# A change to a kernel

A Trainium2 kernel in raw Bass. Each change is traced through the code before it is run; then its result is given, and at the end why.

## The inputs

The reference program's inputs, by name, type and shape:

~~~text
x: float32 [384, 1024]
src: int32 [6528]
dst: int32 [6528]
edge_type_5: int32 [6528]
L0_gnn_edge_type_weights: float32 [4]
L0_gnn_wq: float32 [1024, 1024]
L0_gnn_bq: float32 [1024]
L0_gnn_wk: float32 [1024, 1024]
L0_gnn_bk: float32 [1024]
L0_gnn_wv: float32 [1024, 1024]
L0_gnn_bv: float32 [1024]
L0_gnn_wiq: float32 [1024, 1024]
L0_gnn_biq: float32 [1024]
L0_gnn_wik: float32 [1024, 1024]
L0_gnn_bik: float32 [1024]
L0_gnn_wiv: float32 [1024, 1024]
L0_gnn_biv: float32 [1024]
L0_gnn_wo: float32 [1024, 1024]
L0_gnn_bo: float32 [1024]
L0_ffn_clip_x: float32 [1]
L0_ffn_clip_down: float32 [1]
L0_ffn_w_gate: float32 [352, 1024]
L0_ffn_w_up: float32 [352, 1024]
L0_ffn_w_down: float32 [1024, 352]
~~~

## The kernel

This version passes the check below. Parts that the changes do not touch are left out, as marked.

~~~python
from contextlib import ExitStack
import concourse.bass as bass
from concourse import mybir
F32 = mybir.dt.float32
F32R = mybir.dt.float32r
BF16 = mybir.dt.bfloat16
F16 = mybir.dt.float16
I32 = mybir.dt.int32
ALU = mybir.AluOpType
ACT = mybir.ActivationFunctionType
X_AXIS = mybir.AxisListType.X
AXES = (X_AXIS, mybir.AxisListType.XY)
P = 128
N = 384
NT = N // P
C = 1024
KT = C // P
D = 64
HC = C // 2
E = 6528
EC = 56
GROUPS = 13
LISTS = 3
PER_LIST = E // P // LISTS
I_F = 352
I_TILES = [(0, P), (P, P), (2 * P, I_F - 2 * P)]
IT = len(I_TILES)
RING = 4
STAGE = 2
PIECES = [slice(q * C // 4, (q + 1) * C // 4) for q in range(4)]
CV, CIV, CQ, CK, CPAIR, CO = 0, 8, 16, 24, 32, 48
CHUNKS = 56
BACK = 30
AHEAD = 2
MAGIC = 1.5 * 2.0 ** 23
HALF = 1536.0
HALF_BITS = 0x6600
NO_EDGE = -1e30
QMAX = 127.0
LN_EPS = 1e-5
SCALE = 1.0 / D ** 0.5
BIAS_V, BIAS_Q, BIAS_K, BIAS_IQ, BIAS_IK, BIAS_IV = (KT * i for i in range(6))
def gnn_ffn(nc, x, weights, biases, bias_o, edge_cols, edge_rows, edge_w, clips,
            w_gate_up, w_down, codes, out):
    with ExitStack() as ctx:
        def sb(name, shape, dt):
            return ctx.enter_context(nc.sbuf_tensor(name, shape, dt))
        def sem(name):
            return ctx.enter_context(nc.semaphore(name))
        X = sb("X", [P, NT, C], F32)
        XT = [sb(f"XT{i}", [P, KT, N], F32R) for i in range(2)]
        AT = [sb(f"AT{i}", [P, KT, N], F32R) for i in range(2)]
        QT = [sb(f"QT{i}", [P, KT, N], F32R) for i in range(2)]
        V2 = sb("V2", [P, NT, C], F32)
        stage = sb("stage", [P, STAGE, C], F32)
        ring = [sb(f"ring{i}", [P, RING, C], F32R) for i in range(2)]
        scratch = sb("scratch", [P, 3 * NT * N], F32)
        PT = [[sb(f"PT{h}{i}", [P, NT, N], F32R) for i in range(2)] for h in range(2)]
        Q2 = [[sb(f"Q2{b}{i}", [P, N], F32R) for i in range(2)] for b in range(2)]
        K2 = [sb(f"K2{i}", [P, N], F32R) for i in range(2)]
        ROWS = [slice(h * D, h * D + D) for h in range(2)]
        VA = [sb(f"VA{h}", [P, NT, P], F32R) for h in range(2)]
        guT = sb("guT", [P, KT, 2 * I_F], BF16)
        wdT = sb("wdT", [P, IT, C], BF16)
        ident = sb("ident", [P, P], F32)
# ... lines 66 to 69 left out
        bias = sb("bias", [P, 6 * KT], F32)
# ... lines 71 to 80 left out
        diag = sb("diag", [P, P], F32)
        ew = sb("ew", [P, 8, 4], F32)
        clip = sb("clip", [P, 4, 2], F32)
        stats = sb("stats", [P, NT, 2, 6], F32)
        mv = sb("mv", [P, NT, 2], F32)
        rs = sb("rs", [P, 6, NT], F32)
        smx = sb("smx", [P, 4, 2 * NT], F32)
        wsc = sb("wsc", [P, 2, 4], F32)
        kinds = sb("kinds", [P, 4], F32)
        dsc = sb("dsc", [P, KT], F32)
        gmx = sb("gmx", [P, 13], F32)
        nmean = sb("nmean", [P, NT], F32)
        PS = ctx.enter_context(nc.psum_tensor("PS", [P, 8, HC], F32))
        PROJ, TPOSE, OUT = 0, 2, 1
        def score_bank(p, h, m):
            return 2 + h * NT + m if p < 7 else 2 + (2 * m + h) % 4
        def turn_bank(p, h, m):
            return 2 + h * NT + m if p < 7 else 2 + (h * NT + m) % 4
        INNER_V = ((7, 6, 5), (0, 1, 4))
        KEYS = 4
# ... lines 101 to 104 left out
        FFN_BUF = (2, 0, 1, 2, 0, 1, 0, 1)
        FFN_LANDED = (32, 32, 32, 48, 64, 64, 96, 80)
        SM = [scratch[:, h * NT * N:(h + 1) * NT * N].rearrange("p (t n) -> p t n", t=NT) for h in range(2)]
        mask = scratch[:, 2 * NT * N:3 * NT * N].rearrange("p (t n) -> p t n", t=NT)
        bo_bc = scratch[:, C + I_F:2 * C + I_F]
# ... lines 110 to 118 left out
                                                      for j in range(KT - NT)]
        blank = scratch[:, 3 * C:3 * C + N].rearrange("p (a n) -> p a n", a=1)
        gu_ps = PS[:, 2, :].bitcast(F16).rearrange("p (k i) -> p k i", k=KT)
        dn_ps = PS[:, 3, :].bitcast(F16)[:, 0:IT * P].rearrange("p (i o) -> p i o", i=IT)
        WO, GATE, UP, DOWN, RED = ((0, 6), (7, 4), (5, 2)), (2, 5, 1), (0, 7, 3), ((6, 2, 5, 1), (4, 0, 7, 3)), (5, 4)
        TURNED = ((1, 0, 7), (3, 6, 4))
        def wo_chunk(c):
            if c < RING:
                return [ring[i][:, c, :] for i in range(2)]
            area, at_c = (QT, (c - RING) * C) if c < 7 else (AT, 0)
            return [area[i][:, :, :].rearrange("p k n -> p (k n)")[:, at_c:at_c + C] for i in range(2)]
        def turned(hf, m):
            return PS[:, TURNED[hf][m], :].rearrange("p (k n) -> p k n", k=4)
        stage_in = [sem(f"stage_in{i}") for i in range(STAGE)]
        w_high = sem("w_high")
        w_low = sem("w_low")
        w_used = sem("w_used")
        x_in = [sem(f"x_in{i}") for i in range(NT)]
        edges_in = sem("edges_in")
        small_in = sem("small_in")
        bc_in = sem("bc_in")
        bo_added = sem("bo_added")
        consts = sem("consts")
        dve_chain = sem("dve_chain")
        act_chain = sem("act_chain")
        var_ready = sem("var_ready")
        root_ready = sem("root_ready")
        y_ready = sem("y_ready")
        t_full = sem("t_full")
        t_high = sem("t_high")
        t_low = sem("t_low")
        proj_high = sem("proj_high")
# ... lines 151 to 203 left out
            def __init__(self, eng, s):
                self.eng, self.sem, self.n = eng, s, 0
            def link(self, ins):
                ins.then_inc(self.sem, 1)
                self.n = self.n + 1
            def join(self):
                self.eng.wait_ge(self.sem, self.n)
            def step(self, ins):
                self.link(ins)
                self.join()
# ... lines 214 to 216 left out
            def load(c, slot):
                sp.dma_start(stage[:, slot, :], weights[bass.ds(c, 1), :, :].rearrange("c p n -> p (c n)")
                             ).then_inc(stage_in[slot], 16)
            def load_ffn(s, turned):
                if turned:
                    sp.wait_ge(ffn_full, turned)
                i, j = s // 4, s % 4
                buf = FFN_BUF[s]
                if j < IT:
                    sp.dma_start(gu_in[buf], w_gate_up[IT * i + j:IT * i + j + 1, :, :].rearrange(
                        "s p (b n) -> p (s b) n", b=2)).then_inc(ffn_in[buf], 16)
                sp.dma_start(dn_in[buf], w_down[s:s + 1, :, :].rearrange("s p n -> p (s n)")
                             ).then_inc(ffn_in[buf], 16)
# ... lines 230 to 233 left out
            def chunks(first, last):
                with sp.Fori(first // 2, last // 2) as i:
                    for j in range(2):
                        sp.wait_ge(w_low, 2 * i + (j - 1))
                        load(2 * i + j, j)
            def next_chunk(c):
                sp.wait_ge(w_low, c - 1)
                load(c, c % STAGE)
# ... lines 242 to 274 left out
        def _(pool):
# ... lines 276 to 303 left out
            SRC, DST, KEY, TYP, NEG, VAL = range(6)
# ... lines 305 to 318 left out
            ins.then_inc(cols_ready, 1)
            def low(c, slot):
                pool.wait_ge(w_high, c + 1)
                for piece in PIECES:
                    ins = pool.tensor_tensor(ring[1][:, slot, piece], stage[:, slot % STAGE, piece],
                                             ring[0][:, slot, piece].bitcast(F32), ALU.subtract)
                ins.then_inc(w_low, 1)
            for c in range(CIV + 2):
                low(c, c % RING)
            pool.wait_ge(place_ready, 1)
            for i in range(PER_LIST):
                for b in range(LISTS):
                    t = b * PER_LIST + i
                    if i:
# ... lines 333 to 341 left out
            for b, area in enumerate((SM[0], SM[1], mask)):
                pool.wait_ge(scattered[b], 16 * PER_LIST)
                pool.dma_start(area, codes[b].rearrange("(m p n) -> p m n", m=NT, p=P)).then_inc(code_back, 16)
            pool.wait_ge(w_low, BACK)
            for c in range(BACK, CPAIR + 4):
                low(c, c % RING)
            def spare_low(c):
                pool.wait_ge(w_high, c + 1)
                high, low_part = wo_chunk(c - CO)
                pool.tensor_tensor(low_part, stage[:, c % STAGE, :], high.bitcast(F32), ALU.subtract).then_inc(w_low, 1)
            def pair_v(u):
                for h, r in enumerate(ROWS):
                    if u:
                        pool.wait_ge(o_full, 2 * u + h - 1)
                    pool.tensor_copy(VA[h][:, :, r], V2[:, :, u * P + h * D:u * P + h * D + D]).then_inc(vp_high, 1)
                    pool.wait_ge(vp_high, 2 * u + h + 1)
                    pool.sem_inc(vp_seen, 1)
                    pool.tensor_tensor(VA[h][:, :, ROWS[1 - h]], V2[:, :, u * P + h * D:u * P + h * D + D],
                                       VA[h][:, :, r].bitcast(F32), ALU.subtract).then_inc(vp_low, 1)
            pair_v(0)
            for c in range(CPAIR + 4, 40):
# ... lines 363 to 375 left out
        def _(act):
            chain = Chain(act, act_chain)
            act.dma_start(edges[:, :, :], edge_cols).then_inc(edges_in, 16)
            act.dma_start(erow[:, :], edge_rows).then_inc(edges_in, 16)
            act.dma_start(bias[:, :], biases).then_inc(small_in, 16)
            act.dma_start(ew[:, 0, :], edge_w.rearrange("(a n) -> a n", a=1).to_broadcast([P, 4])
                          ).then_inc(small_in, 16)
# ... lines 383 to 385 left out
            chain.step(act.activation(rs[:, 4, :], kinds[:, 0:NT], ACT.Sqrt))
            def high(c2, c, slot):
                act.wait_ge(stage_in[slot % STAGE], 16 * (c2 + 1))
                act.wait_ge(w_used, c + 1)
                act.activation(ring[0][:, slot, :], stage[:, slot % STAGE, :], ACT.Copy).then_inc(w_high, 1)
            def spare_high(c):
                act.wait_ge(stage_in[c % STAGE], 16 * (c // 2 + 1))
                act.wait_ge(w_used, RING + (CO if c == CHUNKS - 1 else CO - 1))
                act.activation(wo_chunk(c - CO)[0], stage[:, c % STAGE, :], ACT.Copy).then_inc(w_high, 1)
            def t_take(tau, bank, dst):
                act.wait_ge(t_full, tau + 1)
                act.activation(dst, PS[:, bank, 0:N], ACT.Copy).then_inc(t_high, 1)
            for m in range(NT):
                act.wait_ge(var_ready, m + 1)
                act.activation(rs[:, 1, m:m + 1], rs[:, 0, m:m + 1], ACT.Sqrt).then_inc(root_ready, 1)
                if m < AHEAD:
                    high(0, m, m)
                if m == 1:
                    act.dma_start(bo_bc, bias_o.rearrange("(a n) -> a n", a=1).to_broadcast([P, C])
                                  ).then_inc(bc_in, 16)
            for k in range(KT):
                t_take(k, k, XT[0][:, k, :])
            def early(dst, chunk0, bias0):
                with act.Fori(0, 2) as i:
                    for j in range(4):
                        high(2 * i + ((chunk0 + AHEAD + j) // 2), 4 * i + (chunk0 + AHEAD + j), (j + AHEAD) % RING)
                        act.wait_ge(w_used, 4 * i + (RING + chunk0 + j + 1))
                        act.activation(dst[0][:, bass.ds(4 * i + j, 1), :].rearrange("p k n -> p (k n)"),
                                       PS[:, PROJ + j % 2, 0:N], ACT.Identity,
                                       bias=bias[:, bass.ds(4 * i + (bias0 + j), 1)]).then_inc(proj_high, 1)
            act.wait_ge(small_in, 3 * 16)
            def ffn_take(s):
                i, j = s // 4, s % 4
                act.wait_ge(ffn_full, s + 1)
                if j < IT:
                    i0, iw = I_TILES[j]
                    act.activation(guT[:, :, I_F * i + i0:I_F * i + i0 + iw], gu_ps[:, :, 0:iw], ACT.Identity,
                                   bias=minus[:, 0:1])
                cs, last = slice(s * P, (s + 1) * P), I_TILES[2][1]
                act.activation(wdT[:, 0:2, cs], dn_ps[:, 0:2, :], ACT.Identity, bias=minus[:, 0:1])
                act.activation(wdT[0:last, 2, cs], dn_ps[0:last, 2, :], ACT.Identity, bias=minus[0:last, 0:1]
                               ).then_inc(ffn_evac, 1)
            for s in range(8):
                high((s + AHEAD) // 2, s + AHEAD, (s + AHEAD) % RING)
                if s == 7:
                    ffn_take(0)
                act.wait_ge(w_used, RING + s + 1)
                act.activation(AT[0][:, s, :], PS[:, PROJ + s % 2, 0:N], ACT.Identity,
                               bias=bias[:, BIAS_V + s:BIAS_V + s + 1]).then_inc(proj_high, 1)
            for s in range(8):
                high((s + CIV + AHEAD) // 2, s + CIV + AHEAD, (s + AHEAD) % RING)
                if s < 7:
                    ffn_take(s + 1)
                if s % 4 == 3:
                    act.wait_ge(ffn_full, (4, 8)[s // 4])
                    for m in range(NT):
                        if m < NT - 1:
                            act.wait_ge(iv_full, 2 * (s // 4) + m + 1)
                        else:
                            act.wait_ge(w_used, RING + CIV + s + 1)
                        act.activation(V2[:, m, s // 4 * HC:(s // 4 + 1) * HC], PS[:, INNER_V[s // 4][m], :], ACT.Copy
                                       ).then_inc(acc_free, 1)
            chain.step(act.activation(ew[:, 1, :], ew[:, 0, :], ACT.Abs))
            chain.step(act.activation(ew[:, 2, :], ew[:, 1, :], ACT.Exp, scale=-1.0))
            act.activation(ew[:, 3, :], ew[:, 2, :], ACT.Ln, bias=1.0).then_inc(soft_in, 1)
            act.activation(clip[:, 1, :], clip[:, 0, :], ACT.Exp, scale=-1.0).then_inc(soft_in, 1)
            early(QT, CQ, BIAS_Q)
            early(AT, CK, BIAS_K)
            def q_high(t):
                act.wait_ge(w_used, 2 * t + (RING + CPAIR + 1))
                act.activation(Q2[t % 2][0][:, :], PS[:, PROJ, 0:N], ACT.Identity,
                               bias=bias[:, BIAS_IQ + t:BIAS_IQ + t + 1]).then_inc(proj_high, 1)
            def k_high(t):
                act.wait_ge(w_used, 2 * t + (RING + CPAIR + 2))
                act.activation(K2[0][:, :], PS[:, PROJ + (t < 2), 0:N], ACT.Identity,
                               bias=bias[:, BIAS_IK + t:BIAS_IK + t + 1]).then_inc(proj_high, 1)
            def exps(p, h):
                act.wait_ge(greatest_in, 2 * p + h + 1)
                for m in range(NT):
                    ins = act.activation(SM[h][:, m, :], SM[h][:, m, :], ACT.Exp, scale=-1.0,
                                         bias=smx[:, 0, h * NT + m:h * NT + m + 1],
                                         accum_out=smx[:, 2, h * NT + m:h * NT + m + 1])
                ins.then_inc(exp_done, 1)
            def o_take(u, h):
                r = slice(h * D, h * D + D)
                act.wait_ge(o_full, 2 * u + h + 1)
                act.activation(XT[0][r, u, :], PS[r, OUT, 0:N], ACT.Identity,
                               bias=bias[r, BIAS_IV + u:BIAS_IV + u + 1]).then_inc(o_high, 1)
            def probs_high(u, h):
                for m in range(NT):
                    t_take(6 * u + (KT + h * NT + m), turn_bank(u, h, m), PT[h][0][:, m, :])
            def pair_high(c):
                high(c // 2, c, c % RING)
# ... lines 479 to 521 left out
            spare_high(54)
            o_take(7, 0)
            spare_high(55)
            o_take(7, 1)
            chain.step(act.activation(rs[:, 4, :], kinds[:, 0:NT], ACT.Sqrt))
            for m in range(NT):
                act.wait_ge(var_ready, NT + m + 1)
                act.activation(rs[:, 1, m:m + 1], rs[:, 0, m:m + 1], ACT.Sqrt).then_inc(root_ready, 1)
                if m < NT - 1:
                    act.activation(V2[:, m, :], X[:, m, :], ACT.Identity, bias=nmean[:, m:m + 1]).then_inc(centred, 1)
                    act.wait_ge(centred, m + 1)
                    act.wait_ge(red_t, m + 1)
                    act.activation(V2[:, m, :], V2[:, m, :], ACT.Copy, scale=rs[:, 2, m:m + 1]).then_inc(y_scaled, 1)
            chain.step(act.activation(rs[:, 4, :], kinds[:, 0:NT], ACT.Silu))
            act.wait_ge(x_scaled, 1)
# ... lines 537 to 542 left out
            for i, (_, iw) in enumerate(I_TILES):
                act.wait_ge(gu_full, 2 * i + 1)
                act.activation(sig[0:iw, i, :], PS[0:iw, GATE[i], 0:N], ACT.Silu,
                               scale=wsc[0:iw, 0, i:i + 1]).then_inc(sig_ready, 1)
            act.wait_ge(h_scale, 1)
            for i, (_, iw) in enumerate(I_TILES):
                act.activation(hid[0:iw, i, :], hid[0:iw, i, :], ACT.Copy,
                               scale=gmx[0:iw, 12:13]).then_inc(ht_ready, 1)
            act.wait_ge(dsc_ready, 1)
            for j in range(KT):
                act.wait_ge(d_full, j + 1)
                act.activation(down_t[j], PS[:, DOWN[0][j % 4], 0:N], ACT.Copy, scale=dsc[:, j:j + 1]).then_inc(d_scaled, 1)
        @block.tensor
        def _(pe):
            pe.sem_inc(w_used, RING)
            pe.wait_ge(consts, 11)
            def keep_clock(n, columns=slice(0, N), bank=0):
                for _ in range(n):
                    pe.matmul(PS[:, bank, columns], wide[:, 0:P], wide[:, 0:columns.stop - columns.start],
                              start=True, stop=True)
            spare_columns = slice(N, HC)
            keep_clock(48, spare_columns)
            for m in range(NT):
                pe.wait_ge(y_ready, m + 1)
                for k in range(KT):
                    ins = pe.transpose(PS[:, k, m * P:(m + 1) * P], V2[:, m, k * P:(k + 1) * P], ident[:, :])
                    if m == NT - 1:
                        ins.then_inc(t_full, 1)
                if m < NT - 1:
                    keep_clock(14, spare_columns)
            def passes(outs, lhs, rhs, start, stop):
                for n, (a, b) in enumerate(((0, 0), (0, 1), (1, 0))):
                    ins = pe.matmul(outs, lhs[a], rhs[b], start=start and n == 0, stop=stop and n == 2,
                                    skip_group_check=True)
                return ins
            def begin(c, a):
                pe.wait_ge(w_low, c + 1)
                if a is not None:
                    pe.wait_ge(proj_low, a + 1)
            def part(slot, bank, src, ks, turned=False):
                w = [ring[i][:, slot, :].rearrange("p (k o) -> p k o", k=KT) for i in range(2)]
                for k in ks:
                    if turned:
                        pe.wait_ge(t_low, k + 3)
                    ins = passes(PS[:, PROJ + bank, 0:N], [w[i][:, k, :] for i in range(2)],
                                 [src[i][:, k, :] for i in range(2)], k == 0, k == KT - 1)
                return ins
            def finish(ins):
                ins.then_inc(w_used, 1)
            def project(c, a, slot, src):
                begin(c, a)
                finish(part(slot, slot % 2, src, range(KT)))
# ... lines 595 to 607 left out
            def keys(g):
                if g > 1:
                    pe.wait_ge(key_used, g - 1)
                for n in range(4):
                    e = 4 * g + n
                    ins = pe.matmul(PS[:, KEYS + g % 2, n * P:(n + 1) * P],
                                    sel[:, e:e + 1].to_broadcast([2 * EC, P]), rows[:, :], start=True, stop=True,
                                    skip_group_check=True)
                ins.then_inc(key_full, 1)
            for s in range(8):
                begin(s, s)
                finish(part(s % RING, s % 2, XT, range(KT), turned=s == 0))
                if s == 0:
                    pe.wait_ge(rows_ready, 2)
                for g in (2 * s, 2 * s + 1):
                    if g < 13:
                        keys(g)
                if s > 5:
                    ffn_turn(s - 6)
            for c in range(8):
                i, j = c // 4, c % 4
                pe.wait_ge(w_low, CIV + c + 1)
                if i == 0:
                    pe.wait_ge(proj_low, 2 * j + 4)
# ... lines 632 to 654 left out
            def score(p, tiles):
                for m in tiles:
                    for n, (a, b) in enumerate(((0, 0), (0, 1), (1, 0))):
                        for h, r in enumerate(ROWS):
                            ins = pe.matmul(PS[:, score_bank(p, h, m), 0:N], Q2[p % 2][a][r, m * P:(m + 1) * P],
                                            K2[b][r, :], start=n == 0, stop=n == 2)
                            if n == 2:
                                ins.then_inc(s_full[h], 1)
            def turn_probs(u, h):
                pe.wait_ge(p_ready, 2 * u + h + 1)
                for m in range(NT):
                    if u == 7 and (h, m) > (1, 0):
                        pe.wait_ge(t_low, 2 + KT + 6 * u + m)
                    for n in range(NT):
                        ins = pe.transpose(PS[:, turn_bank(u, h, m), n * P:(n + 1) * P],
                                           SM[h][:, n, m * P:(m + 1) * P], ident[:, :])
                    ins.then_inc(t_full, 1)
            def weigh(u, h):
                pe.wait_ge(vp_low, 2 * u + h + 1)
                if u or h:
                    pe.wait_ge(o_low, 2 * u + h)
                pe.wait_ge(t_low, 2 + KT + 6 * u + NT * (h + 1))
                for m in range(NT):
                    for s in range(2):
                        ins = pe.matmul(PS[:, OUT, 0:N], VA[h][:, m, :], PT[h][s][:, m, :],
                                        start=(m, s) == (0, 0), stop=(m, s) == (NT - 1, 1))
                ins.then_inc(o_full, 1)
            def pair_part(c, ks, bank=0):
                return part(c % RING, bank, QT if c % 2 == 0 else AT, ks)
            def pair_project(c, bank=0):
                finish(pair_part(c, range(KT), bank))
# ... lines 686 to 712 left out
            def output(m, hf, js):
                for j in js:
                    w = [chunk[:, :].rearrange("p (k o) -> p k o", k=2) for chunk in wo_chunk(4 * hf + j)]
                    if m == 0 or (m, hf) == (1, 0):
                        pe.wait_ge(w_low, CO + 4 * hf + j + 1)
                        pe.wait_ge(o_low, 4 * (j + 1))
                    for k2 in range(2):
                        k = 2 * j + k2
                        ins = passes(PS[:, WO[m][hf], :], [XT[i][:, k, m * P:(m + 1) * P] for i in range(2)],
                                     [w[i][:, k2, :] for i in range(2)], k == 0, k == KT - 1)
                    if j == 3:
                        ins.then_inc(wo_full, 1)
# ... lines 725 to 756 left out
            def turn_y(m, hf):
                pe.wait_ge(y_scaled, m + 1 if m < NT - 1 else NT + hf)
                for k in range(4):
                    kc = 4 * hf + k
                    ins = pe.transpose(turned(hf, m)[:, k, :], V2[:, m, kc * P:(kc + 1) * P], ident[:, :])
                ins.then_inc(yt_full, 1)
            def spread_max(n, at_col, turns):
                pe.wait_ge(red_t, turns)
                pe.transpose(PS[:, RED[n], 0:P], gmx[:, at_col:at_col + 1].to_broadcast([P, P]), ident[:, :]
                             ).then_inc(red_b, 1)
# ... lines 767 to 779 left out
            def gate_up(hf, g, i):
                i0, iw = I_TILES[i]
                for k in range(4 * hf, 4 * hf + 4):
                    ins = pe.matmul(PS[0:iw, (GATE, UP)[g][i], 0:N], guT[:, k, g * I_F + i0:g * I_F + i0 + iw],
                                    xqT[:, k, :], start=(k == 0), stop=(k == KT - 1), skip_group_check=True)
                if hf == 1:
                    ins.then_inc(gu_full, 1)
# ... lines 787 to 800 left out
            def down(j):
                if j >= 4:
                    pe.wait_ge(d_scaled, j - 3)
                for i, (_, iw) in enumerate(I_TILES):
                    if j == 0:
                        pe.wait_ge(hq_ready, i + 1)
                    ins = pe.matmul(PS[:, DOWN[0][j % 4], 0:N], wdT[0:iw, i, j * P:(j + 1) * P], hq[0:iw, i, :],
                                    start=(i == 0), stop=(i == IT - 1))
                ins.then_inc(d_full, 1)
            def turn_back(j):
                pe.wait_ge(d_scaled, j + 1)
                if j >= 4:
                    pe.wait_ge(y_out, j - 3)
                for m in range(NT):
                    ins = pe.transpose(PS[:, DOWN[1][j % 4], m * P:(m + 1) * P], down_t[j][:, m * P:(m + 1) * P], ident[:, :])
                ins.then_inc(back_full, 1)
# ... lines 817 to 822 left out
        @block.vector
        def _(dve):
            chain = Chain(dve, dve_chain)
            dve.sem_inc(t_low, 2)
            dve.sem_inc(proj_low, 2)
            def moments(m):
                for g in range(2):
                    chain.link(dve.bn_stats(stats[:, m, g, :], X[:, m, g * HC:(g + 1) * HC]))
                chain.join()
                chain.step(dve.bn_aggr(mv[:, m, :], stats[:, m, :, :].rearrange("p a b -> p (a b)")))
                dve.tensor_scalar(rs[:, 0, m:m + 1], mv[:, m, 1:2], LN_EPS, None, ALU.add).then_inc(var_ready, 1)
            def norm(n, m):
                v, root, inv, two = (rs[:, c, m:m + 1] for c in range(4))
                dve.wait_ge(root_ready, NT * n + m + 1)
                chain.step(dve.reciprocal(inv, root))
                chain.step(dve.scalar_tensor_tensor(two, inv, v, root, ALU.mult, ALU.add))
                chain.step(dve.tensor_scalar(two, two, 0.5, None, ALU.mult))
                chain.step(dve.reciprocal(inv, two))
                dve.tensor_scalar(V2[:, m, :], X[:, m, :], mv[:, m, 0:1], inv,
                                  ALU.subtract, ALU.mult).then_inc(y_ready, 1)
            dve.wait_ge(consts, 6)
            dve.tensor_scalar(diag[:, :], ident[:, :], 1.75, None, ALU.mult)
            for m in range(NT):
                dve.wait_ge(x_in[m], 16)
                moments(m)
                if m:
                    norm(0, m - 1)
            norm(0, NT - 1)
            def t_rest(tau, bank, high, low):
                dve.wait_ge(t_high, tau + 1)
                dve.tensor_tensor(low, PS[:, bank, 0:N], high.bitcast(F32), ALU.subtract).then_inc(t_low, 1)
            for k in range(KT):
                t_rest(k, k, XT[0][:, k, :], XT[1][:, k, :])
            SRC, DST, KEY, TYP, NEG, VAL = range(6)
            def tile_low(a, k, b, dst, col):
                dve.wait_ge(proj_high, a + 1)
                at_k = [dst[s][:, bass.ds(k, 1), :].rearrange("p k n -> p (k n)") for s in range(2)]
                dve.scalar_tensor_tensor(at_k[1], PS[:, PROJ + b, 0:N], bias[:, bass.ds(col, 1)],
                                         at_k[0].bitcast(F32), ALU.add, ALU.subtract).then_inc(proj_low, 1)
            dve.wait_ge(small_in, 3 * 16)
            def once(g):
                if g > 1:
                    dve.wait_ge(key_used, g - 1)
                dve.wait_ge(key_full, g + 1)
                for n in range(4):
                    e = 4 * g + n
                    ins = dve.scalar_tensor_tensor(later[:, g % 2 * 4 + n, :], PS[:, KEYS + g % 2, n * P:(n + 1) * P],
                                                   ecol[:, KEY, e:e + 1], tri[:, :], ALU.is_equal, ALU.mult,
                                                   accum_out=dup[:, e:e + 1])
                ins.then_inc(key_used, 1)
# ... lines 873 to 888 left out
            dve.wait_ge(cols_ready, 1)
            def low(c):
                dve.wait_ge(w_high, c + 1)
                dve.tensor_tensor(ring[1][:, c % RING, :], stage[:, c % STAGE, :], ring[0][:, c % RING, :].bitcast(F32),
                                  ALU.subtract).then_inc(w_low, 1)
            for s in range(8):
                tile_low(s, s, s % 2, AT, BIAS_V + s)
                for g in (2 * s, 2 * s + 1):
                    if g < GROUPS:
                        once(g)
                if s == 6:
                    dve.wait_ge(key_used, GROUPS)
                    used = slice(0, LISTS * PER_LIST)
                    dve.scalar_tensor_tensor(place[:, used], dup[:, used], 2.0 ** 20, ecol[:, KEY, used], ALU.mult, ALU.add
                                             ).then_inc(place_ready, 1)
                if 3 < s < 7:
                    ffn_step(s - 4)
            dve.wait_ge(w_low, CIV + 2)
            for s in range(3, 8):
                low(CIV + s - 1)
                ffn_step(s)
            for c in range(CIV + 7, CIV + 10):
                low(c)
            dve.wait_ge(bc_in, 16)
            for s in range(8):
                low(CQ + 2 + s)
                if s < 2 * NT:
                    m, cs = s // 2, slice(s % 2 * HC, (s % 2 + 1) * HC)
                    dve.tensor_tensor(X[:, m, cs], X[:, m, cs], bo_bc[:, cs], ALU.add).then_inc(bo_added, 1)
                tile_low(s + 8, s, s % 2, QT, s + BIAS_Q)
            dve.wait_ge(soft_in, 2)
# ... lines 920 to 924 left out
            def k_tile(s):
                if CK + 2 + s < BACK:
                    low(CK + 2 + s)
                tile_low(s + 16, s, s % 2, AT, s + BIAS_K)
# ... lines 929 to 943 left out
            def weight_of(w):
                chain.step(dve.tensor_scalar(SM[1], kind, kinds[:, w:w + 1], ew[:, 5, w:w + 1], ALU.is_equal, ALU.mult))
                chain.step(dve.tensor_tensor(mask, mask, SM[1], ALU.add))
# ... lines 947 to 950 left out
            def q_low(t):
                dve.wait_ge(proj_high, 2 * t + 25)
                dve.scalar_tensor_tensor(Q2[t % 2][1][:, :], PS[:, PROJ, 0:N], bias[:, BIAS_IQ + t:BIAS_IQ + t + 1],
                                         Q2[t % 2][0][:, :].bitcast(F32), ALU.add, ALU.subtract).then_inc(proj_low, 1)
            def k_low(t):
                dve.wait_ge(proj_high, 2 * t + 26)
                dve.scalar_tensor_tensor(K2[1][:, :], PS[:, PROJ + (t < 2), 0:N], bias[:, BIAS_IK + t:BIAS_IK + t + 1],
                                         K2[0][:, :].bitcast(F32), ALU.add, ALU.subtract).then_inc(proj_low, 1)
            def masked(p, h, tiles):
                for m in tiles:
                    dve.wait_ge(s_full[h], NT * p + m + 1)
                    dve.sem_inc(s_seen, 1)
                    ins = dve.tensor_tensor_reduce(SM[h][:, m, :], PS[:, score_bank(p, h, m), 0:N], mask[:, m, :],
                                                   -SCALE, 3e38, ALU.add, ALU.min,
                                                   smx[:, 0, h * NT + m:h * NT + m + 1])
                    if (p, m) == (7, 0):
                        ins.then_inc(s_free, 1)
                    if m == NT - 1:
                        ins.then_inc(greatest_in, 1)
            def normalise(p, h):
                hs = slice(h * NT, (h + 1) * NT)
                dve.wait_ge(exp_done, 2 * p + h + 1)
                chain.step(dve.reciprocal(smx[:, 3, hs], smx[:, 2, hs]))
                for m in range(NT):
                    ins = dve.tensor_scalar(SM[h][:, m, :], SM[h][:, m, :], smx[:, 3, h * NT + m:h * NT + m + 1],
                                            None, ALU.mult)
                ins.then_inc(p_ready, 1)
            def o_rest(u, h):
                r = ROWS[h]
                dve.wait_ge(o_high, 2 * u + h + 1)
                chain.step(dve.scalar_tensor_tensor(XT[1][r, u, :], PS[r, OUT, 0:N], bias[r, BIAS_IV + u:BIAS_IV + u + 1],
                                                    XT[0][r, u, :].bitcast(F32), ALU.add, ALU.subtract))
                dve.tensor_tensor(XT[1][r, u, :], PS[ROWS[1 - h], OUT, 0:N], XT[1][r, u, :].bitcast(F32), ALU.add
                                  ).then_inc(o_low, 1)
            def probs_low(u, h):
                for m in range(NT):
                    t_rest(6 * u + (KT + h * NT + m), turn_bank(u, h, m), PT[h][0][:, m, :], PT[h][1][:, m, :])
# ... lines 988 to 1023 left out
            def greatest(n):
                dve.wait_ge(red_b, n + 1)
                chain.step(dve.tensor_reduce(gmx[:, 9 + n:10 + n], PS[:, RED[n], 0:P], X_AXIS, ALU.max))
                return dve.reciprocal(gmx[:, 11 + n:12 + n], gmx[:, 9 + n:10 + n])
            most, least, over, under = (smx[:, c, :] for c in range(4))
            for m in range(NT):
                mean, inv = mv[:, m, 0:1], rs[:, 2, m:m + 1]
                for hf in range(2):
# ... lines 1032 to 1035 left out
                    dve.tensor_tensor_reduce(X[:, m, cs], PS[:, WO[m][hf], :], X[:, m, cs], 1.0, -3e38,
                                             ALU.add, ALU.max, most[:, t:t + 1]).then_inc(x_added, 1)
                    dve.wait_ge(x_added, t + 1)
                    chain.link(dve.bn_stats(stats[:, m, hf, :], X[:, m, cs]))
# ... lines 1040 to 1043 left out
                if m < NT - 1:
                    dve.tensor_scalar(nmean[:, m:m + 1], mean, -1.0, None, ALU.mult)
                dve.tensor_scalar(rs[:, 0, m:m + 1], mv[:, m, 1:2], LN_EPS, None, ALU.add).then_inc(var_ready, 1)
                if m == NT - 1:
                    chain.step(dve.tensor_reduce(least[:, t:t + 1], X[:, m, cs], X_AXIS, ALU.min))
                t = 2 * m
                chain.link(dve.tensor_scalar(over[:, m:m + 1], most[:, t:t + 1], most[:, t + 1:t + 2], mean,
                                             ALU.max, ALU.subtract))
                chain.link(dve.tensor_scalar(under[:, m:m + 1], least[:, t:t + 1], least[:, t + 1:t + 2], mean,
                                             ALU.min, ALU.subtract))
                dve.wait_ge(root_ready, NT + m + 1)
                chain.step(dve.reciprocal(inv, rs[:, 1, m:m + 1]))
                chain.link(dve.scalar_tensor_tensor(over[:, m:m + 1], under[:, m:m + 1], -1.0, over[:, m:m + 1],
                                                    ALU.mult, ALU.max))
                chain.step(dve.scalar_tensor_tensor(rs[:, 3, m:m + 1], inv, rs[:, 0, m:m + 1], rs[:, 1, m:m + 1],
                                                    ALU.mult, ALU.add))
                chain.link(dve.tensor_scalar(over[:, m:m + 1], over[:, m:m + 1], clip[:, 2, 0:1], None, ALU.mult))
                chain.step(dve.reciprocal(inv, rs[:, 3, m:m + 1]))
                if m:
                    dve.wait_ge(red_t, m)
                    dve.scalar_tensor_tensor(gmx[:, m:m + 1], over[:, m:m + 1], inv, gmx[:, m - 1:m],
                                             ALU.mult, ALU.max).then_inc(red_t, 1)
                else:
                    dve.tensor_tensor(gmx[:, m:m + 1], over[:, m:m + 1], inv, ALU.mult).then_inc(red_t, 1)
            def last_y(hf):
                cs = slice(hf * HC, (hf + 1) * HC)
                dve.tensor_scalar(V2[:, NT - 1, cs], X[:, NT - 1, cs], mv[:, NT - 1, 0:1], rs[:, 2, NT - 1:NT],
                                  ALU.subtract, ALU.mult).then_inc(y_scaled, 1)
            dve.wait_ge(y_scaled, NT - 1)
            last_y(0)
            greatest(0).then_inc(x_scaled, 1)
            last_y(1)
            dve.tensor_scalar(wsc[:, :, :], fsc[:, 1, :, 0].rearrange("p (g i) -> p g i", g=2), gmx[:, 9:10], 2.0,
                              ALU.mult, ALU.mult).then_inc(scales_ready, 1)
            def round_off(src, dst):
                chain.step(dve.tensor_scalar(src, src, QMAX, -QMAX - 1.0, ALU.min, ALU.max))
                return dve.tensor_scalar(dst, src, MAGIC, MAGIC, ALU.add, ALU.subtract)
# ... lines 1081 to 1108 left out
NAMES = ["x", "weights", "biases", "bias_o", "edge_cols", "edge_rows", "edge_w", "clips",
# ... lines 1110 to 1114 left out
    def tiles(w):
        return np.asarray(w).reshape(KT, P, KT, P).transpose(0, 3, 2, 1).reshape(KT, P, C)
    def halves(w):
        return np.asarray(w).reshape(2, HC, 4, 2, P).transpose(0, 2, 4, 3, 1).reshape(8, P, C)
# ... lines 1119 to 1137 left out
def kernel(**inputs):
# ... lines 1139 to 1143 left out
    args = [nc.dram_tensor(f"in_{n}", arrays[f"in_{n}"].shape, mybir.dt.from_np(arrays[f"in_{n}"].dtype),
                           kind="ExternalInput").ap() for n in NAMES]
    out = nc.dram_tensor("out", (N, C), F32, kind="ExternalOutput").ap()
    codes = [nc.dram_tensor(f"codes{b}", (N * N,), F32, kind="Internal").ap() for b in range(LISTS)]
# ... lines 1148 to 1151 left out
~~~

## The check

Each version is built for the chip and then run in the instruction-level simulator with its race detector on. The run must end, and the outputs must be finite and agree with the reference within bounds. A version can fail by a data race, a semaphore race, a deadlock, NaN or inf, wrong values, a read of memory that it has not written, or a refusal by the build. The simulator fills memory that was never written with NaN and refuses most reads of bytes that still belong to an earlier tile.

## Change 1, to the kernel above

~~~diff
--- before.py
+++ after.py
@@ -84,6 +84,7 @@
         stats = sb("stats", [P, NT, 2, 6], F32)
         mv = sb("mv", [P, NT, 2], F32)
         rs = sb("rs", [P, 6, NT], F32)
+        sums = sb("sums", [P, 3], F32)
         smx = sb("smx", [P, 4, 2 * NT], F32)
         wsc = sb("wsc", [P, 2, 4], F32)
         kinds = sb("kinds", [P, 4], F32)
@@ -122,6 +123,8 @@
         dn_ps = PS[:, 3, :].bitcast(F16)[:, 0:IT * P].rearrange("p (i o) -> p i o", i=IT)
         WO, GATE, UP, DOWN, RED = ((0, 6), (7, 4), (5, 2)), (2, 5, 1), (0, 7, 3), ((6, 2, 5, 1), (4, 0, 7, 3)), (5, 4)
         TURNED = ((1, 0, 7), (3, 6, 4))
+        flat = PS[:, :, :].rearrange("p b n -> p (b n)")
+        V_BANK = (6, 7, 0, 1, 0, 1, 0, 1)
         def wo_chunk(c):
             if c < RING:
                 return [ring[i][:, c, :] for i in range(2)]
@@ -141,6 +144,7 @@
         consts = sem("consts")
         dve_chain = sem("dve_chain")
         act_chain = sem("act_chain")
+        sums_in = sem("sums_in")
         var_ready = sem("var_ready")
         root_ready = sem("root_ready")
         y_ready = sem("y_ready")
@@ -323,6 +327,7 @@
                     ins = pool.tensor_tensor(ring[1][:, slot, piece], stage[:, slot % STAGE, piece],
                                              ring[0][:, slot, piece].bitcast(F32), ALU.subtract)
                 ins.then_inc(w_low, 1)
+            pool.wait_ge(y_ready, NT + 1)
             for c in range(CIV + 2):
                 low(c, c % RING)
             pool.wait_ge(place_ready, 1)
@@ -395,16 +400,21 @@
             def t_take(tau, bank, dst):
                 act.wait_ge(t_full, tau + 1)
                 act.activation(dst, PS[:, bank, 0:N], ACT.Copy).then_inc(t_high, 1)
-            for m in range(NT):
-                act.wait_ge(var_ready, m + 1)
-                act.activation(rs[:, 1, m:m + 1], rs[:, 0, m:m + 1], ACT.Sqrt).then_inc(root_ready, 1)
-                if m < AHEAD:
-                    high(0, m, m)
-                if m == 1:
-                    act.dma_start(bo_bc, bias_o.rearrange("(a n) -> a n", a=1).to_broadcast([P, C])
-                                  ).then_inc(bc_in, 16)
+            act.wait_ge(var_ready, 1)
+            act.activation(rs[:, 1, 0:1], rs[:, 0, 0:1], ACT.Sqrt).then_inc(root_ready, 1)
+            act.wait_ge(x_in[1], 16)
+            chain.step(act.activation(V2[:, 1, :], X[:, 1, :], ACT.Identity, accum_out=sums[:, 0:1]))
+            chain.step(act.activation(sums[:, 1:2], sums[:, 0:1], ACT.Copy, scale=-1.0 / C))
+            act.activation(V2[:, 1, :], X[:, 1, :], ACT.Square, bias=sums[:, 1:2], accum_out=sums[:, 2:3]
+                           ).then_inc(sums_in, 1)
+            act.wait_ge(var_ready, 2)
+            act.activation(rs[:, 1, 1:NT], rs[:, 0, 1:NT], ACT.Sqrt).then_inc(root_ready, 1)
+            for c in range(AHEAD):
+                high(0, c, c)
+            act.dma_start(bo_bc, bias_o.rearrange("(a n) -> a n", a=1).to_broadcast([P, C])).then_inc(bc_in, 16)
             for k in range(KT):
-                t_take(k, k, XT[0][:, k, :])
+                act.wait_ge(t_full, k + 1 + (k % 4 == 2))
+                act.activation(XT[0][:, k, :], flat[:, k * N:(k + 1) * N], ACT.Copy).then_inc(t_high, 1)
             def early(dst, chunk0, bias0):
                 with act.Fori(0, 2) as i:
                     for j in range(4):
@@ -430,7 +440,7 @@
                 if s == 7:
                     ffn_take(0)
                 act.wait_ge(w_used, RING + s + 1)
-                act.activation(AT[0][:, s, :], PS[:, PROJ + s % 2, 0:N], ACT.Identity,
+                act.activation(AT[0][:, s, :], PS[:, V_BANK[s], 0:N], ACT.Identity,
                                bias=bias[:, BIAS_V + s:BIAS_V + s + 1]).then_inc(proj_high, 1)
             for s in range(8):
                 high((s + CIV + AHEAD) // 2, s + CIV + AHEAD, (s + AHEAD) % RING)
@@ -525,7 +535,7 @@
             o_take(7, 1)
             chain.step(act.activation(rs[:, 4, :], kinds[:, 0:NT], ACT.Sqrt))
             for m in range(NT):
-                act.wait_ge(var_ready, NT + m + 1)
+                act.wait_ge(var_ready, 2 + m + 1)
                 act.activation(rs[:, 1, m:m + 1], rs[:, 0, m:m + 1], ACT.Sqrt).then_inc(root_ready, 1)
                 if m < NT - 1:
                     act.activation(V2[:, m, :], X[:, m, :], ACT.Identity, bias=nmean[:, m:m + 1]).then_inc(centred, 1)
@@ -561,15 +571,18 @@
                     pe.matmul(PS[:, bank, columns], wide[:, 0:P], wide[:, 0:columns.stop - columns.start],
                               start=True, stop=True)
             spare_columns = slice(N, HC)
-            keep_clock(48, spare_columns)
+            keep_clock(42, spare_columns, 6)
             for m in range(NT):
                 pe.wait_ge(y_ready, m + 1)
                 for k in range(KT):
-                    ins = pe.transpose(PS[:, k, m * P:(m + 1) * P], V2[:, m, k * P:(k + 1) * P], ident[:, :])
+                    if (m, k) == (NT - 1, KT // 2):
+                        pe.wait_ge(y_ready, NT + 1)
+                    at_km = k * N + m * P
+                    ins = pe.transpose(flat[:, at_km:at_km + P], V2[:, m, k * P:(k + 1) * P], ident[:, :])
                     if m == NT - 1:
                         ins.then_inc(t_full, 1)
-                if m < NT - 1:
-                    keep_clock(14, spare_columns)
+                if m == 0:
+                    keep_clock(36, spare_columns, 6)
             def passes(outs, lhs, rhs, start, stop):
                 for n, (a, b) in enumerate(((0, 0), (0, 1), (1, 0))):
                     ins = pe.matmul(outs, lhs[a], rhs[b], start=start and n == 0, stop=stop and n == 2,
@@ -579,11 +592,9 @@
                 pe.wait_ge(w_low, c + 1)
                 if a is not None:
                     pe.wait_ge(proj_low, a + 1)
-            def part(slot, bank, src, ks, turned=False):
+            def part(slot, bank, src, ks):
                 w = [ring[i][:, slot, :].rearrange("p (k o) -> p k o", k=KT) for i in range(2)]
                 for k in ks:
-                    if turned:
-                        pe.wait_ge(t_low, k + 3)
                     ins = passes(PS[:, PROJ + bank, 0:N], [w[i][:, k, :] for i in range(2)],
                                  [src[i][:, k, :] for i in range(2)], k == 0, k == KT - 1)
                 return ins
@@ -614,9 +625,32 @@
                                     sel[:, e:e + 1].to_broadcast([2 * EC, P]), rows[:, :], start=True, stop=True,
                                     skip_group_check=True)
                 ins.then_inc(key_full, 1)
+            def low_last(s):
+                w = [ring[i][:, s, :].rearrange("p (k o) -> p k o", k=KT) for i in range(2)]
+                outs = PS[:, V_BANK[s], 0:N]
+                pe.wait_ge(w_high, s + 1)
+                def rest(k):
+                    if s == 0:
+                        pe.wait_ge(t_low, 2 + k + 1)
+                    pe.matmul(outs, w[0][:, k, :], XT[1][:, k, :], start=False, stop=False, skip_group_check=True)
+                for k in range(KT):
+                    if s == 0:
+                        pe.wait_ge(t_high, k + 1)
+                    pe.matmul(outs, w[0][:, k, :], XT[0][:, k, :], start=k == 0, stop=False, skip_group_check=True)
+                    if k:
+                        rest(k - 1)
+                rest(KT - 1)
+                pe.wait_ge(w_low, s + 1)
+                for k in range(KT):
+                    ins = pe.matmul(outs, w[1][:, k, :], XT[0][:, k, :], start=False, stop=k == KT - 1,
+                                    skip_group_check=True)
+                return ins
             for s in range(8):
-                begin(s, s)
-                finish(part(s % RING, s % 2, XT, range(KT), turned=s == 0))
+                if s < 2:
+                    finish(low_last(s))
+                else:
+                    begin(s, s)
+                    finish(part(s % RING, V_BANK[s], XT, range(KT)))
                 if s == 0:
                     pe.wait_ge(rows_ready, 2)
                 for g in (2 * s, 2 * s + 1):
@@ -826,33 +860,46 @@
             dve.sem_inc(t_low, 2)
             dve.sem_inc(proj_low, 2)
             def moments(m):
+                dve.wait_ge(x_in[m], 16)
                 for g in range(2):
                     chain.link(dve.bn_stats(stats[:, m, g, :], X[:, m, g * HC:(g + 1) * HC]))
                 chain.join()
                 chain.step(dve.bn_aggr(mv[:, m, :], stats[:, m, :, :].rearrange("p a b -> p (a b)")))
-                dve.tensor_scalar(rs[:, 0, m:m + 1], mv[:, m, 1:2], LN_EPS, None, ALU.add).then_inc(var_ready, 1)
-            def norm(n, m):
-                v, root, inv, two = (rs[:, c, m:m + 1] for c in range(4))
-                dve.wait_ge(root_ready, NT * n + m + 1)
-                chain.step(dve.reciprocal(inv, root))
-                chain.step(dve.scalar_tensor_tensor(two, inv, v, root, ALU.mult, ALU.add))
-                chain.step(dve.tensor_scalar(two, two, 0.5, None, ALU.mult))
-                chain.step(dve.reciprocal(inv, two))
-                dve.tensor_scalar(V2[:, m, :], X[:, m, :], mv[:, m, 0:1], inv,
+                return dve.tensor_scalar(rs[:, 0, m:m + 1], mv[:, m, 1:2], LN_EPS, 0.25, ALU.add, ALU.mult)
+            def norm(m, cs=slice(0, C)):
+                dve.tensor_scalar(V2[:, m, cs], X[:, m, cs], mv[:, m, 0:1], rs[:, 2, m:m + 1],
                                   ALU.subtract, ALU.mult).then_inc(y_ready, 1)
             dve.wait_ge(consts, 6)
             dve.tensor_scalar(diag[:, :], ident[:, :], 1.75, None, ALU.mult)
-            for m in range(NT):
-                dve.wait_ge(x_in[m], 16)
-                moments(m)
-                if m:
-                    norm(0, m - 1)
-            norm(0, NT - 1)
+            moments(0).then_inc(var_ready, 1)
+            dve.wait_ge(root_ready, 1)
+            chain.step(dve.reciprocal(rs[:, 2, 0:1], rs[:, 1, 0:1]))
+            dve.wait_ge(var_ready, 1)
+            chain.step(dve.scalar_tensor_tensor(rs[:, 3, 0:1], rs[:, 2, 0:1], rs[:, 0, 0:1], rs[:, 1, 0:1],
+                                                ALU.mult, ALU.add))
+            chain.step(dve.reciprocal(rs[:, 2, 0:1], rs[:, 3, 0:1]))
+            norm(0)
+            chain.link(moments(2))
+            dve.wait_ge(sums_in, 1)
+            chain.link(dve.tensor_scalar(mv[:, 1, 0:1], sums[:, 1:2], -1.0, None, ALU.mult))
+            dve.tensor_scalar(rs[:, 0, 1:2], sums[:, 2:3], 0.25 / C, 0.25 * LN_EPS, ALU.mult, ALU.add).then_inc(var_ready, 1)
+            v, root, inv, two = (rs[:, c, 1:NT] for c in range(4))
+            dve.wait_ge(root_ready, 2)
+            chain.step(dve.reciprocal(inv, root))
+            dve.wait_ge(var_ready, 2)
+            chain.step(dve.tensor_tensor(two, inv, v, ALU.mult))
+            chain.step(dve.tensor_tensor(two, two, root, ALU.add))
+            chain.step(dve.reciprocal(inv, two))
+            norm(1)
+            norm(2, slice(0, HC))
+            norm(2, slice(HC, C))
             def t_rest(tau, bank, high, low):
                 dve.wait_ge(t_high, tau + 1)
                 dve.tensor_tensor(low, PS[:, bank, 0:N], high.bitcast(F32), ALU.subtract).then_inc(t_low, 1)
             for k in range(KT):
-                t_rest(k, k, XT[0][:, k, :], XT[1][:, k, :])
+                dve.wait_ge(t_high, k + 1)
+                dve.tensor_tensor(XT[1][:, k, :], flat[:, k * N:(k + 1) * N], XT[0][:, k, :].bitcast(F32), ALU.subtract
+                                  ).then_inc(t_low, 1)
             SRC, DST, KEY, TYP, NEG, VAL = range(6)
             def tile_low(a, k, b, dst, col):
                 dve.wait_ge(proj_high, a + 1)
@@ -892,7 +939,7 @@
                 dve.tensor_tensor(ring[1][:, c % RING, :], stage[:, c % STAGE, :], ring[0][:, c % RING, :].bitcast(F32),
                                   ALU.subtract).then_inc(w_low, 1)
             for s in range(8):
-                tile_low(s, s, s % 2, AT, BIAS_V + s)
+                tile_low(s, s, V_BANK[s], AT, BIAS_V + s)
                 for g in (2 * s, 2 * s + 1):
                     if g < GROUPS:
                         once(g)
@@ -1051,7 +1098,7 @@
                                              ALU.max, ALU.subtract))
                 chain.link(dve.tensor_scalar(under[:, m:m + 1], least[:, t:t + 1], least[:, t + 1:t + 2], mean,
                                              ALU.min, ALU.subtract))
-                dve.wait_ge(root_ready, NT + m + 1)
+                dve.wait_ge(root_ready, 2 + m + 1)
                 chain.step(dve.reciprocal(inv, rs[:, 1, m:m + 1]))
                 chain.link(dve.scalar_tensor_tensor(over[:, m:m + 1], under[:, m:m + 1], -1.0, over[:, m:m + 1],
                                                     ALU.mult, ALU.max))
~~~

### Trace

1. Hunks in order.
- New SBUF `sums` [P,3]; `flat` view of PSUM; `V_BANK` (6,7,0,1,0,1,0,1); new semaphore `sums_in`.
- Pool waits `y_ready` 4 before its first `low`.
- ACT: tile 1 statistics move to ACT; two Sqrt calls; `t_take` loop reads `flat`.
- ACT: `V_BANK` in the V phase; second LN waits `var_ready` 2+m+1.
- PE: `keep_clock` in bank 6; transposes go to `flat`; `part` loses `turned`; new `low_last` for s=0,1.
- DVE: `moments`, `norm` and the first LN rewritten; `XT[1]` from `flat`; `tile_low` on `V_BANK`; `root_ready` 2+m+1.

2. `sums` adds 12 bytes per partition. The total cannot be formed because several allocations are left out, and the growth is small.

3. ACT statistics. ACT waits `x_in[1]` 16, writes scratch into `V2[:,1,:]` with `accum_out=sums[:, 0:1]`, and `chain.step` joins. Next, `sums[:,1:2]` = -sum/1024, also joined. Square with that bias rewrites `V2[:,1,:]` and gives `sums[:,2:3]` = 1024*var. Each read has a joined writer, and the two V2 writes are separated by joins. DVE waits `sums_in` 1 before reading `sums`, and `norm(1)` writes `V2[:,1]` after that wait. `norm(1)` also reads `X[:,1]` with no `x_in[1]` wait on DVE, but `sums_in` follows ACT's wait on it. Closed.

4. Arithmetic. `moments` gives (var+eps)*0.25. For tile 1, `sums*0.25/C + 0.25*LN_EPS` is the same quantity. Root is s/2 with s = sqrt(var+eps), inv is 2/s, two = (2/s)(s²/4)+s/2 = s, and the last reciprocal is 1/s. The removed multiply by 0.5 is absorbed. `mv[:,1,0:1]` = -(-mean). The second LN computes its own `rs[:,0]`, so the 0.25 does not reach it.

5. Are the DVE waits complete? `rs[:,0,0]` is covered by `var_ready` 1. `chain.link(moments(2))` is not joined at once, yet ACT reads `rs[:,0,1:NT]` after only `var_ready` 2. The increment sits on a later DVE instruction. The Trainium skill's PSUM page states that the VectorE queue is strict FIFO, and a pending dependence on an earlier DVE instruction would have to complete out of order to matter. For DVE itself, `chain.step(reciprocal(inv, root))` joins all linked counts before `two` is formed, and `var_ready` 2 covers column 1. The link on `mv[:,1,0:1]` is joined there too, before `norm(1)`.

6. Counts. First LN: `var_ready` 2, `root_ready` 2; the second uses 2+m+1 on both sides, giving 3, 4, 5. `y_ready`: norm(0), norm(1), two halves of norm(2) make 4. PE waits 1, 2, 3, then 4 before k=4 of m=2. k=0..3 read V2 columns 0..511, the first half. Pool's wait for 4 is reachable, as nothing in DVE's first LN needs `w_low`. ACT needs `var_ready` 2, DVE needs `sums_in` 1, issued earlier by ACT. No cycle.

7. Transposes into `flat`. A tile starts at 384k+128m, a multiple of 128, so it never crosses a 512-column bank; the last is 2944..3071 in bank 5. Last-pass writes (m=2) land for k=0..7 in banks 0,1,2,2,3,4,5,5. ACT reads banks k=0: 0; k=1: 0,1; k=2: 1,2; k=3: 2; k=4: 3; k=5: 3,4; k=6: 4,5; k=7: 5. Could PE write a bank being read? k=2 touches bank 2, which k=3 still writes; the wait is 2+1+1=4. k=6 waits 8. Others touch only finished banks. `keep_clock` uses bank 6. Closed for PE.

8. Could ACT and DVE meet in a bank? DVE reads k after `t_high` k+1, while ACT may already read k+1. k=0 and k=1 share bank 0, k=1 and k=2 share bank 1, and so on except between 3 and 4. Both are reads of disjoint columns, so no value depends on order. The PSUM page of the Trainium skill lists simultaneous ScalarE and VectorE reads of one bank and quadrant as a collision on silicon. Nothing orders DVE's read of k behind ACT's k+1. The bytes accessed are disjoint and only read, so as a memory race there is none; whether the detector counts read against read is not shown. This stays open as a risk.

9. `low_last`. s=0 uses bank 6, s=1 bank 7, untouched by readers of `flat`. The k=0 matmul has start and clears bank 6's bits; the rest accumulate. For s=0 the waits are `t_high` k+1 for `XT[0]` and `t_low` 2+k+1 for `XT[1]`; k=7 needs 10. The sum is w0x0 + w0x1 + w1x0, as in `passes`. `ring[0]` is covered by `w_high` s+1, `ring[1]` by `w_low` s+1. `w_used` still rises once per chunk through `finish`.

10. Reuse of banks. `keys(0)` writes bank 4 after PE has waited `t_low` 10, so every `flat` read is over. s=2 takes bank 0 under the same fact; s=4 waits `proj_low` 5, meaning tile_low(2) done (2 preset plus 3). Inner V takes banks 7,6,5: for c=0 PE waits `proj_low` 4, so tile_low(0) and (1) have left banks 6 and 7. ACT's read of them precedes DVE's through `proj_high`. Unseen ffn lines cannot be judged; the views shown use banks 2 and 3.

11. Legality. ACT and DVE may read PSUM, and the Trainium skill's advanced page allows one instruction to read several banks. DVE's subtraction has one PSUM operand. `ACT.Square`, Identity and Copy with float scale are ordinary operands. The `bo_bc` DMA still comes after both `high` calls.

12. Weighing. Values, counts and write-against-read bank order close. The riskiest new access is the bank-crossing read of `flat`; against PE it is closed by `act.wait_ge(t_full, k + 1 + (k % 4 == 2))`. The only remaining risk is the ACT and DVE read overlap of step 8, which would appear as a bank conflict if reads are counted against reads. A pass is the likelier forecast, with B as the alternative.

Verdict before the run: it passes the check (chance of passing: 64 in 100).

### Result

The version failed with a data race.

~~~text
PsumBankConflict: PSUM bank conflict (core 0): DVE READ(PS) and the earlier Activation READ(PS) both use PSUM bank 0, partitions 0-31, and nothing orders them: the earlier instruction is Activation instruction #16 and engine DVE is only synchronized with Activation instructions through #15.
Prior Instruction I-690 : ACT Activation wait:S[t_full]>=2 out=[dt.float32r@XT0_set+384:[[3072, 128], [1, 384]]] in=[dt.float32@PS_set+384:[[4096, 128], [1, 384]], 0, 1, 0] func=ActivationFunctionType.Copy  update:S[t_high]++1
Current Instruction I-3649 : DVE TensorTensor wait:S[t_high]>=1 out=[dt.float32r@XT1_set:[[3072, 128], [1, 384]]] in=[dt.float32@PS_set:[[4096, 128], [1, 384]], dt.float32@XT0_set:[[3072, 128], [1, 384]]] op=AluOpType.subtract  update:S[t_low]++1
~~~

## Trying a fix

Step 8 found this: I-3649 is DVE's k = 0 subtraction, `t_high` 1; I-690 is ACT's k = 1 copy, Activation #16. Both read bank 0, and DVE is synchronised only through #15. DVE must wait for the next copy wherever slices share a bank, within each group of four.

~~~diff
--- before.py
+++ after.py
@@ -898,5 +898,5 @@
                 dve.tensor_tensor(low, PS[:, bank, 0:N], high.bitcast(F32), ALU.subtract).then_inc(t_low, 1)
             for k in range(KT):
-                dve.wait_ge(t_high, k + 1)
+                dve.wait_ge(t_high, k + 1 + (k % 4 < 3))
                 dve.tensor_tensor(XT[1][:, k, :], flat[:, k * N:(k + 1) * N], XT[0][:, k, :].bitcast(F32), ALU.subtract
                                   ).then_inc(t_low, 1)
~~~

The waits become 2, 3, 4, 4, 6, 7, 8, 8. Slices two or more apart share no bank, and slice 3 ends where bank 3 begins, so every shared-bank read is ordered. ACT's copies wait only on `t_full`, so no cycle arises, and eight increments suffice. PE enters bank 4 after `t_low` 10. The main risk is another fault hidden by this one, in the new statistics, `low_last` or left-out lines. Chance of passing: 82 in 100.

The patched version passed the check.

The run confirms that `k + 1 + (k % 4 < 3)` orders the reads of shared banks; the patched version was not run on a chip. It cures the fault and keeps the packed `flat` layout. It gives up the overlap of DVE's read of k with ACT's of k+1 where the two slices share a bank; at k = 3 the next slice lies in another bank and the overlap stays. The wait could instead stand in ACT's copy loop, on `t_low`. The forecast's "left-out lines" remain unseen.

## Why change 1 failed

Two engines may not read one PSUM bank and quadrant at once, even at disjoint columns: the Trainium skill's PSUM page measured such ScalarE and VectorE reads colliding, with wrong data. Before the change `t_take(k, k, ...)` gave each k its own bank, with DVE's read behind `t_high`. On a chip the values read would be at risk when the reads overlap; this kernel was not run on one.

The trace in hindsight. Step 8 found the pair, its banks and the missing order, then left it open: "whether the detector counts read against read is not shown". Yet the PSUM page, cited in that very step, counts reads against reads. The phrase "so no value depends on order" contradicts that page. Step 12 then closed only "write-against-read bank order" and ranked the unclosed overlap below a pass. Comparing the wait of k + 1 with the columns of k=0 and k=1 was enough to settle it before the run.

Step 5 closes soundly: the increment to `var_ready` 2 sits on a later DVE instruction than `chain.link(moments(2))`, and the VectorE queue is strict FIFO. The patched version keeps those lines and passes the check. The bank lists in step 7 recount correctly.

To carry over. When a change packs tiles so that neighbours share a PSUM bank, check every pair of accesses by two different engines among TensorE, ScalarE and VectorE by bank and quadrant, reads against reads included. Where a pair shares both, require that semaphores order it, directly or through other waits, even where the columns are disjoint.
